# A change to a kernel

A Trainium2 kernel in raw Bass. Each change is traced through the code before it is run; then its result is given, and at the end why.

## The inputs

The reference program's inputs, by name, type and shape:

~~~text
x: float32 [16, 128, 128]
cond_1024: float32 [16, 128]
L0_cond_Wx: float32 [128, 512]
L0_cond_Wh: float32 [128, 512]
L0_cond_b: float32 [512]
L0_attn_Wq: float32 [128, 16, 64]
L0_attn_Wkv_down: float32 [128, 32]
L0_attn_Wk_up: float32 [32, 16, 64]
L0_attn_Wv_up: float32 [32, 16, 64]
L0_attn_Wout: float32 [16, 64, 128]
L0_cond2_Wz: float32 [256, 128]
L0_cond2_bz: float32 [128]
L0_cond2_Wr: float32 [256, 128]
L0_cond2_br: float32 [128]
L0_cond2_Wh: float32 [256, 128]
L0_cond2_bh: float32 [128]
L0_cond2_Wp: float32 [128, 128]
L0_cond2_bp: float32 [128]
L0_ffn_gate_w: float32 [8, 128]
L0_ffn_w1: float32 [8, 128, 512]
L0_ffn_b1: float32 [8, 512]
L0_ffn_w2: float32 [8, 512, 128]
L0_ffn_b2: float32 [8, 128]
~~~

## The kernel

This version passes the check below. Parts that the changes do not touch are left out, as marked.

~~~python
import numpy as np
import concourse.bass as bass
from concourse import mybir
from contextlib import ExitStack
B, T, D = 16, 128, 128
H, HD, LD = 16, 64, 32
E, F = 8, 512
GS = 8
TOK = GS * B
NG = T // GS
TB = 32
NBLK = T // TB
HQ = 128 // TB
HG = H // HQ
BQ = B // (TB // GS)
PAD = T * B
FC = F // 128
NEG = -1.0e30
SH = 256.0
SW = 256.0
SP = SH * SW
def build(nc, a, out):
# ... lines 23 to 25 left out
    ALU = mybir.AluOpType
    ACT = mybir.ActivationFunctionType
    AX = mybir.AxisListType
    ds = bass.ds
    ctx = ExitStack()
    with ctx:
        def sb(name, shape, dt=f32):
            return ctx.enter_context(nc.sbuf_tensor(name, shape, dt))
        def pb(name, shape, dt=f32):
            return ctx.enter_context(nc.psum_tensor(name, shape, dt))
        def sem(name):
            return ctx.enter_context(nc.semaphore(name))
# ... lines 38 to 64 left out
        Wvo = sb("Wvo", [128, HG, D])
# ... lines 66 to 80 left out
        still = sb("still", [128, 512], bf16)
# ... lines 82 to 94 left out
        P = sb("P", [128, BQ, HG, T])
        PTs = sb("PTs", [128, 2, HG, 128])
        rs = sb("rs", [128, HG])
        On = sb("On", [128, HG, LD])
        OT = sb("OT", [128, HG, BQ, TB])
# ... lines 100 to 126 left out
        acc = sb("acc", [128, 2, D])
        pL = [pb(f"pL{n}", [128, 4, GS, B]) for n in range(2)]
        p2 = pb("p2", [128, 512])
        p3 = pb("p3", [128, 512])
        p4 = pb("p4", [128, 512])
        p5 = pb("p5", [128, 512])
        p6 = pb("p6", [128, 512])
        p7 = pb("p7", [128, 512])
        pS = [p2, p3]
        pT, pQ, pO, pM = p4, p5, p6, p7
        pG = pL
        pHA, pHB, pY, pR = p2, p3, [p4, p5], p6
        loaded = sem("loaded")
        loaded2 = sem("loaded2")
        loaded3 = sem("loaded3")
        loaded_x = sem("loaded_x")
        stacked2 = sem("stacked2")
# ... lines 144 to 167 left out
        lat_done = sem("lat_done")
        q_done = sem("q_done")
        lat_staged = sem("lat_staged")
        lat_turned = sem("lat_turned")
# ... lines 172 to 181 left out
        rs_done = sem("rs_done")
        on_done = sem("on_done")
        ot_done = sem("ot_done")
# ... lines 185 to 198 left out
        route = sem("route")
# ... lines 200 to 205 left out
        l2b = sem("l2b")
        acc_done = sem("acc_done")
        stored = [sem(f"stored{n}") for n in range(2)]
        block = ctx.enter_context(nc.Block())
        def whole(t):
            return t[tuple(slice(None) for _ in t.shape)]
        LOADS = [(ident, "ident"), (ind32, "ind"), (gscale, "gscale"), (bias, "bias"), (h0T, "h0T"),
                 (lWx, "lWx"), (lWh, "lWh")]
# ... lines 214 to 218 left out
        CLEARED = [P, lT, qbd, latN, OT, stx, hidA, hidB, ghi, glo, acc, gates]
        NSET = len(CLEARED) + 7
        LAST = BQ * 4 * (NBLK - 1)
        SETG = 7
        SETD = 2 + 4 + 4 + 2 + 1
        SETA = 12
        ROUTE = 18
        @block.sync
        def _(sp):
            sp.sem_inc(stored[0], 16)
            for t, name in LOADS:
                sp.dma_start(whole(t), a[name]).then_inc(loaded, 16)
            for q in range(HQ):
                sp.dma_start(Wkvd[:, q, :], a["Wkvd"]).then_inc(loaded2, 16)
            sp.wait_ge(split, 1)
            for n in range(3):
                sp.dma_start(biasP[4 * n:4 * n + 4, :, :], whole(bpart[n])).then_inc(stacked, 16)
            for t, name in LOADS3[:-2]:
                sp.dma_start(whole(t), a[name]).then_inc(loaded3, 16)
            sp.wait_ge(split, 2)
            for n in range(3):
                sp.dma_start(b2P[n:n + 1, :], whole(b2part[n])).then_inc(stacked2, 16)
            for t, name in LOADS3[-2:]:
                sp.dma_start(whole(t), a[name]).then_inc(loaded3, 16)
            with sp.Fori(0, NG // 2) as i:
                for hf in range(2):
                    sp.wait_ge(acc_done, 16 * i + (8 * hf + 5) + 1)
                    sp.dma_start(out[ds(i * (2 * TOK) + hf * TOK, TOK), :], acc[:, 1 - hf, :]).then_inc(stored[1 - hf], 16)
            for hf in range(2):
                sp.wait_ge(acc_done, 8 * (NG + hf) + 5 + 1)
                sp.dma_start(out[(NG + hf) * TOK:(NG + hf + 1) * TOK, :], acc[:, 1 - hf, :]).then_inc(stored[1 - hf], 16)
            for n in range(2):
                sp.wait_ge(stored[n], 16 * (NG // 2 + 2 - n))
        @block.gpsimd
        def _(pool):
            pool.sem_inc(latn_done, 1)
            for t in CLEARED:
                pool.memset(whole(t), 0.0).then_inc(set_pool, 1)
            pool.memset(xT[:, PAD:], 0.0).then_inc(set_pool, 1)
            pool.memset(x1T[:, 0:TOK], 0.0).then_inc(set_pool, 1)
            pool.memset(x1T[:, TOK + PAD:], 0.0).then_inc(set_pool, 1)
            pool.memset(g8[:, 0:2 * GS, :], 0.0).then_inc(set_pool, 1)
            pool.memset(g8[:, 2 * GS + 1, :], SH / 2).then_inc(set_pool, 1)
            pool.memset(whole(ones3), 1.0).then_inc(set_pool, 1)
            pool.wait_ge(set_pool, NSET - 1)
            pool.memset(latN[:, :, LD:LD + 1], 1.0).then_inc(set_pool, 1)
            pool.wait_ge(loaded3, N3)
            pool.tensor_scalar(whole(w1hi), whole(w1), SW, None, ALU.mult).then_inc(w1_split, 1)
            pool.tensor_scalar(whole(w1), whole(w1), SW, None, ALU.mult).then_inc(w1_split, 1)
            pool.wait_ge(w1_split, 2)
            pool.tensor_tensor(whole(w1lo), whole(w1), whole(w1hi), ALU.subtract).then_inc(w1_split, 1)
            pool.wait_ge(w1_split, 3)
            for j in range(NBLK):
                rows = slice(TB * j, TB * (j + 1))
                with pool.Fori(0, 2) as i:
                    for hf in range(2):
                        turn = 2 * i + (4 * j + hf)
                        b0 = 2 * BQ * i + BQ * hf
                        pool.wait_ge(lat_done, 4 * (j + 1) + 1 + 1)
                        pool.wait_ge(lat_turned, turn + 1)
                        pool.tensor_copy(latS[rows, :, :],
                                         latT[rows, ds(b0, BQ), GS + TB * j:GS + TB * (j + 1)]).then_inc(lat_staged, 1)
                        pool.wait_ge(q_done, 4 * (j + 1) + 1 + 1)
                        for k in range(BQ):
                            if k == 2:
                                pool.wait_ge(lat_turned, turn + 1 + 1)
                                pool.tensor_copy(latN[rows, ds(b0, BQ), 0:LD], latR[rows, :, :]).then_inc(latn_done, 1)
                            pool.wait_ge(s_mm, BQ * turn + (k + 1))
                            for q in range(HQ - (j == NBLK - 1)):
                                r = slice(32 * q, 32 * q + 32)
                                pool.tensor_copy(qbd[r, k % 2, :, q, :], qT[r, j % 2, :, ds(b0 + k, 1), :]
                                                 .rearrange("p g o t -> p g (o t)")).then_inc(qbd_done, 1)
            def stage(G, off):
                pool.wait_ge(r_mm, 2 * G + 1)
                pool.tensor_copy(whole(stx), x1T[:, off]).then_inc(stx_done, 1)
            pool.wait_ge(x1_done, 4 * NBLK + 1)
            with pool.Fori(0, NG // 2) as i:
                for hf in range(2):
                    stage(2 * i + hf, ds(i * (2 * TOK) + hf * TOK, TOK))
            stage(NG, slice(NG * TOK, (NG + 1) * TOK))
        @block.tensor
        def _(pe):
            def mm(out, lhsT, rhs, start=False, stop=True):
                return nc.tensor.matmul(out, lhsT=lhsT, rhs=rhs, start=start, stop=stop, skip_group_check=True)
            def flat(t):
                return t.rearrange("p a b -> p (a b)")
            def keep_warm(n):
                for _ in range(n):
                    mm(pM[:, :], still[:, 0:128], still[:, :], start=True)
            pe.sem_inc(s_mm, 2)
            pe.sem_inc(pt_mm, BQ)
            for x in (r_mm, l1a, l1b, l2a, l2b):
                pe.sem_inc(x, 1)
            pe.wait_ge(set_still, 2)
            keep_warm(12)
            pe.wait_ge(loaded2, N2)
            for h in range(H):
                mm(p2[:, LD * h:LD * (h + 1)], WqT[:, h, :], WkT[:, h, :], start=True)
            for h in range(H):
                q, g = h % HQ, h // HQ
                last = mm(p3[32 * q:32 * q + 32, D * g:D * (g + 1)], WvT[:, h, :], Wout[:, h, :], start=True)
            last.then_inc(fold_mm, 1)
            pe.wait_ge(set_pool, NSET)
            pe.wait_ge(set_dve, SETD)
# ... lines 323 to 325 left out
            def l_fill(G, hf, g):
                if g == 0:
                    mm(pL[hf][:, :, :, :].rearrange("p g s b -> p (g s b)"), biasP[:, 0, :], ind[:, :], start=True)
                return mm(pL[hf][:, g, :, :].rearrange("p s b -> p (s b)"), lWx[:, g, :], xT[:, ds(G * TOK, TOK)])
            for g in range(4):
                l_fill(0, 0, g)
            def lat_q(turn, hf):
                src = h16[:, GS * (1 - hf):GS * (2 - hf), :].rearrange("p s b -> p (s b)")
                pe.wait_ge(l_h, GS * turn + 1)
                pe.wait_ge(lat_done, turn + 1)
                pe.wait_ge(q_done, turn + 1)
                mm(pM[:, 0:TOK], flat(Wkvd[:, :, :]), src, start=True).then_inc(lat_mm, 1)
                for g in range(HG):
                    last = mm(pQ[:, TOK * g:TOK * (g + 1)], flat(Wqk[:, HQ * g:HQ * (g + 1), :]), src, start=True)
                last.then_inc(q_mm, 1)
            def project(turn, bank=pO):
                pe.wait_ge(ot_done, BQ * turn + 1)
                if bank is pM:
                    pe.wait_ge(x1_done, turn)
                for g in range(HG):
                    last = mm(bank[:, 256:256 + TOK], Wvo[:, g, :], flat(OT[:, g, :, :]), start=(g == 0))
                last.then_inc(proj_mm, 1)
            def scores(n, k, L, b, last_block=False):
                if last_block:
                    pe.wait_ge(qbd_done, 3 * n + (LAST + 3))
                    pe.wait_ge(qbd_last, n - (LAST - 1))
                else:
                    pe.wait_ge(qbd_done, 4 * n + 4)
                pe.wait_ge(sub_done, n + 1)
                S = pS[k % 2]
                mm(S[:, :].rearrange("p (g t) -> p g t", g=HG)[:, :, L - TB:L], ident16[:, :],
                   cmask[:, :, :], start=True)
                for g in range(HG):
                    last = mm(S[:, T * g:T * g + L], flat(qbd[:, k % 2, g, :, :]),
                              latT[:, ds(b, 1), GS:GS + L].rearrange("p o t -> p (o t)"))
                last.then_inc(s_mm, 1)
            def turn_probs(n, k, L):
                pe.wait_ge(exp_done, n + 1)
                pe.wait_ge(pt_done, n + 1)
                for g in range(HG):
                    last = nc.tensor.transpose(pT[:, 128 * g:128 * (g + 1)], P[:, k, g, :], ident[:, :])
                last.then_inc(pt_mm, 1)
            def values(n, k, L, b, turn, last_block=False):
                pe.wait_ge(pt_done, n + 1 + 1)
                if k == 0:
                    pe.wait_ge(latn_done, turn + 1 + 1)
                    if not last_block:
                        pe.wait_ge(x1_done, turn + 1)
                pe.wait_ge(on_done, n + 1)
                for g in range(HG):
                    last = mm(pO[:, (LD + 1) * g:(LD + 1) * (g + 1)], PTs[0:L, k % 2, g, :],
                              latN[0:L, ds(b, 1), :].rearrange("p o c -> p (o c)"), start=(g == 0))
                last.then_inc(o_mm, 1)
            def attention(s, turn, L, b0):
                if s == 1:
                    project(turn)
                if 4 <= s <= 7:
                    values(BQ * turn + (s - 4), s - 4, L, b0 + (s - 4), turn)
                if 3 <= s <= 6:
                    turn_probs(BQ * turn + (s - 3), s - 3, L)
                if 1 <= s <= 4:
                    scores(BQ * turn + (s - 1), s - 1, L, b0 + (s - 1))
            FILLS = (2, 5, 6, 7)
            WARM = [[0, 4, 4, 5, 5, 4, 4, 5], [0, 1, 2, 2, 1, 2, 2, 3], [0, 1, 1, 1, 1, 2, 2, 3], [0, 0, 1, 1, 0, 1, 1, 3]]
            for p in range(NBLK):
                with pe.Fori(0, 2) as i:
                    for hf in range(2):
                        G = 2 * i + (4 * p + hf)
                        for s in range(GS):
                            pe.wait_ge(l_hi, GS * G + (s + 1))
                            for g in range(4):
                                mm(pL[hf][:, g, s, :], lWhi[:, g, :], hhi[:, :])
                                mm(pL[hf][:, g, s, :], lWlo[:, g, :], hhi[:, :])
                            pe.wait_ge(l_lo, GS * G + (s + 1))
                            for g in range(4):
                                last = mm(pL[hf][:, g, s, :], lWhi[:, g, :], hlo[:, :])
                            last.then_inc(l_gates, 1)
                            if s == 0:
                                lat_q(G, hf)
                            if p > 0:
                                attention(s, G - 4, TB * p, 2 * BQ * i + BQ * hf)
                            if s in FILLS:
                                l_fill(G + 1, 1 - hf, FILLS.index(s))
                            if s == 1:
                                pe.wait_ge(lat_done, G + 2)
                            if s > 0:
                                keep_warm(WARM[p][s])
            def last_attention(i, first, slots=BQ):
                for k in range(slots):
                    n = 4 * i + (LAST + k)
                    if slots == BQ:
                        scores(n, k, T, 4 * i + k, True)
                    else:
                        k += BQ
                    if slots < BQ and k == BQ or slots == BQ and not (first and k == 0):
                        turn_probs(n - 1, (k - 1) % BQ, T)
                    for _ in range(WARM_LAST):
                        mm(pQ[:, :], still[:, 0:128], still[:, :], start=True)
                    if slots == BQ and k == 2:
                        project(i + 4 * (NBLK - 1), pM)
                    if not (first and k < 2):
                        values(n - 2, (k - 2) % BQ, T, 4 * i + (k % BQ if slots < BQ else k) - 2, i + 4 * (NBLK - 1), True)
            WARM_LAST = 1
            lat_q(4 * NBLK, 0)
            pe.wait_ge(lat_done, 4 * NBLK + 1 + 1)
            pe.wait_ge(q_done, 4 * NBLK + 1 + 1)
            last_attention(0, True)
            with pe.Fori(1, 4) as i:
                last_attention(i, False)
            last_attention(4, False, 2)
            project(4 * NBLK, pM)
            def g_fill(G, hf, g):
                if g == 0:
                    mm(pG[hf][:, :, :, :].rearrange("p g s b -> p (g s b)"), biasP[:, 1, :], ind[:, :], start=True)
                return mm(pG[hf][:, g, :, :].rearrange("p s b -> p (s b)"), gWx[:, g, :], x1T[:, ds(G * TOK + TOK, TOK)])
            pe.wait_ge(x1_done, 4 * NBLK + 1)
            pe.wait_ge(set_gru, SETG + 1)
            pe.wait_ge(stacked2, 16 * 3)
            for g in range(3):
                g_fill(0, 0, g)
            mm(pY[1][:, :], ones3[:, :], b2P[:, 512:1024], start=True)
            mm(pHB[:, 0:2 * TOK], biasP[:, 1, :], ind[:, 0:2 * TOK], start=True).then_inc(opened, 1)
            pe.wait_ge(w1_split, 3)
            def route_x(G, hf):
                pe.wait_ge(route, ROUTE * G + 1)
                pe.wait_ge(stx_done, G + 1)
                mm(pR[:, 0:E], g8[:, GS * (1 - hf):GS * (2 - hf), :].rearrange("p s b -> p (s b)"), gateW[:, :],
                   start=True).then_inc(r_mm, 1)
                nc.tensor.transpose(pR[:, 128:256], stx[:, :], ident[:, :]).then_inc(r_mm, 1)
            def layer1(G, hf, e, half):
                bank, free, done = ((pHA, gelu_a, l1a), (pHB, gelu_b, l1b))[half]
                pe.wait_ge(free, E * G + (e + half) + 1)
                hi, lo = (t[:, GS * (1 - hf):GS * (2 - hf), :].rearrange("p s b -> p (s b)") for t in (ghi, glo))
                for c in range(2):
                    Y, cols = bank[:, TOK * c:TOK * (c + 1)], slice(128 * (2 * half + c), 128 * (2 * half + c + 1))
                    mm(Y, w1hi[:, e, cols], hi, start=(c == 0))
                    mm(Y, w1hi[:, e, cols], lo)
                    last = mm(Y, w1lo[:, e, cols], hi)
                last.then_inc(done, 1)
            def layer2(G, e, half, chunks=(0, 1)):
                hid, ready, done = ((hidA, gelu_a, l2a), (hidB, gelu_b, l2b))[half]
                Y = pY[e // 4]
                if half == 0 and e % 4 == 0 and 0 in chunks:
                    pe.wait_ge(acc_done, 8 * G + (e + 1) + 1)
                    mm(Y[:, :], ones3[:, :], b2P[:, 512 * (e // 4):512 * (e // 4) + 512], start=True)
                if 0 in chunks:
                    pe.wait_ge(ready, E * G + ((e + 1) % E + half) + 1)
                for c in chunks:
                    last = mm(Y[:, D * (e % 4):D * (e % 4 + 1)], hid[:, c, :], w2[:, e, 2 * half + c, :])
                if c == 1:
                    last.then_inc(done, 1)
            def gru_turn(i, hf, gru, experts, steps=GS):
                G = 2 * i + hf
                for s in range(steps):
                    if gru:
                        if s % 4 == 0:
                            pe.wait_ge(g_p, 2 * G + (s // 4 + 1))
                            W = gW1
                            for g in range(2):
                                last = mm(pG[hf][:, g, s, :], W[:, g, :], gp)
                        else:
                            W = gW2
# ... lines 488 to 492 left out
                            for g in range(2):
                                last = mm(pG[hf][:, g, s, :], gWhi[:, g, :], glo[:, GS * hf + s - 1, :])
                        last.then_inc(g_rz, 1)
                    if experts and s == 0:
                        pe.wait_ge(g_lo, GS * G + 1)
# ... lines 498 to 521 left out
        def _(act):
            A = nc.scalar.activation
# ... lines 524 to 542 left out
            A(Wqk[:, :, :].rearrange("p h c -> p (h c)"), p2[:, :], ACT.Copy, scale=1.0 / SH / HD ** 0.5).then_inc(set_act, 1)
            A(Wvo[:, :, :].rearrange("p g d -> p (g d)"), p3[:, :], ACT.Copy).then_inc(set_act, 1)
            def q_copy(turn, par, t0):
                act.wait_ge(q_mm, turn + 1)
                A(qT[:, ds(par, 1), :, :, ds(t0, GS)].rearrange("p o g b t -> p (o g) b t"), pQ[:, :].rearrange("p (g s b) -> p g b s", g=HG, b=B),
                  ACT.Copy).then_inc(q_done, 1)
            def exps(n, k, L):
                act.wait_ge(sub_done, n + 3)
                A(P[:, k, :, 0:L], P[:, k, :, 0:L], ACT.Exp).then_inc(exp_done, 1)
            def pt_copy(n, k, L):
                act.wait_ge(pt_mm, n + (BQ + 1))
                A(PTs[0:L, k % 2, :, :].rearrange("p g q -> p (g q)"), pT[0:L, :], ACT.Copy).then_inc(pt_done, 1)
            def last_query(n, k, b):
                act.wait_ge(s_mm, n + 1)
                r = slice(128 - 32, 128)
                A(qbd[r, k % 2, :, HQ - 1, :], qT[r, (NBLK - 1) % 2, :, ds(b, 1), :]
                  .rearrange("p g o t -> p g (o t)"), ACT.Copy).then_inc(qbd_last, 1)
            def last_attention(i, first, last):
                for k in range(BQ):
                    n = 4 * i + (LAST + k)
                    if not (first and k == 0):
                        exps(n - 1, (k - 1) % BQ, T)
                    if not (last and k == BQ - 1):
                        last_query(n + 1, k + 1, 4 * i + k + 1)
                    if not (first and k == 0):
                        pt_copy(n - 1, (k - 1) % BQ, T)
            for p in range(NBLK):
                with act.Fori(0, 2) as i:
                    for hf in range(2):
                        G = 2 * i + (4 * p + hf)
                        turn = 2 * i + (4 * p + hf - 4)
                        for s in range(GS):
                            act.wait_ge(l_gates, GS * G + (s + 1))
                            A(lT[:, 0:4, :], pL[hf][:, :, s, :], ACT.Tanh, scale=1.0 / SP).then_inc(l_tanh, 1)
                            act.wait_ge(l_c, GS * G + (s + 1))
                            A(lC[:, :], lT[:, 4, :], ACT.Tanh, scale=0.5).then_inc(l_tc, 1)
                            if s == 0 and hf == 0:
                                was, now = (p - 1) % 2, p % 2
                                q_copy(G, i * (now - was) + was, i * (GS - (TB - GS)) + (TB - GS))
                            if s == 0 and hf == 1:
                                q_copy(G, p % 2, 2 * GS * i)
                            if p > 0:
                                L = TB * p
                                if 2 <= s <= 5:
                                    exps(BQ * turn + (s - 2), s - 2, L)
                                if 3 <= s <= 6:
                                    pt_copy(BQ * turn + (s - 3), s - 3, L)
            q_copy(4 * NBLK, (NBLK - 1) % 2, TB - GS)
            act.wait_ge(q_done, 4 * NBLK + 1 + 1)
            last_query(LAST, 0, 0)
            last_attention(0, True, False)
            with act.Fori(1, 3) as i:
                last_attention(i, False, False)
            last_attention(3, False, True)
            exps(LAST + B - 1, BQ - 1, T)
            pt_copy(LAST + B - 1, BQ - 1, T)
            act.wait_ge(loaded3, N3)
            A(gW1[:, :, :], gWh[:, :, :], ACT.Copy, scale=0.5 * SP).then_inc(set_gru, 1)
# ... lines 601 to 607 left out
            def gelu(n, e, half, step):
                bank, hid, full, read, done = ((pHA, hidA, l1a, l2a, gelu_a), (pHB, hidB, l1b, l2b, gelu_b))[half]
                act.wait_ge(full, n + 1)
                act.wait_ge(read, step + 1)
                for c in range(2):
                    last = A(hid[:, c, :], bank[:, TOK * c:TOK * (c + 1)], ACT.Gelu,
                             bias=b1[:, e, 2 * half + c:2 * half + c + 1], scale=1.0 / SP)
                last.then_inc(done, 1)
            def gru_turn(i, hf, gru, experts, steps=GS):
                G = 2 * i + hf
                for s in range(steps):
# ... lines 619 to 621 left out
                    gelu(E * G + s, (s - 1) % E, 1, E * G + s)
                    if s == 2 and experts:
                        act.wait_ge(route, ROUTE * G + 4 + 1)
                        A(th[:, :], low[:, :], ACT.Tanh, scale=0.5).then_inc(th_done, 1)
                    if gru:
                        act.wait_ge(g_cand, GS * G + (s + 1))
                        A(gC[:, :], pG[hf][:, 2, s, :], ACT.Tanh, scale=1.0 / SP).then_inc(g_c, 1)
                    if experts:
                        gelu(E * G + (s + 1), s, 0, E * G + (s + 1))
                    if gru and s % 4 == 3:
                        act.wait_ge(g_prop, 2 * G + (s // 4 + 1))
                        A(gp, pG[hf][:, 3, s, :], ACT.Tanh, scale=1.0 / SP).then_inc(g_p, 1)
            A(th[:, :], still[:, 0:E], ACT.Gelu)
            act.wait_ge(opened, 1)
            with act.Fori(0, NG // 2) as i:
                for hf in range(2):
                    gru_turn(i, hf, True, True)
            gru_turn(NG // 2, 0, False, True)
            gru_turn(NG // 2, 1, False, False, 1)
        @block.vector
        def _(dve):
            V = nc.vector
            dve.sem_inc(sub_done, 2)
            for x in (lat_turned, lat_done, ot_done, on_done, acc_done, route):
                dve.sem_inc(x, 1)
            steps = [0]
            def link(ins):
                steps[0] += 1
                ins.then_inc(set_dve, 1)
                dve.wait_ge(set_dve, steps[0])
            def split3(x, res, parts):
                link(V.tensor_copy(whole(parts[0]), whole(x)))
                link(V.tensor_tensor(whole(res), whole(x), whole(parts[0]), ALU.subtract))
                link(V.tensor_copy(whole(parts[1]), whole(res)))
                link(V.tensor_tensor(whole(res), whole(res), whole(parts[1]), ALU.subtract))
                V.tensor_copy(whole(parts[2]), whole(res)).then_inc(split, 1)
            V.memset(whole(still), 0.0).then_inc(set_still, 1)
            V.memset(h16[:, 0:2 * GS - 1, :], 0.0).then_inc(set_still, 1)
            dve.wait_ge(loaded, N1)
# ... lines 661 to 667 left out
            split3(b2, b2res, b2part)
            link(V.tensor_copy(cmask[:, :, :], mask32[:, :].unsqueeze(1).to_broadcast([128, HG, TB])))
            for x in (l_hi, l_lo, l_h, g_lo):
                dve.sem_inc(x, 1)
            assert steps[0] == SETD
            dve.wait_ge(set_pool, NSET)
            def lat_copy(n):
                dve.wait_ge(lat_mm, n + 1)
                V.tensor_copy(latT[:, :, ds(n * GS, GS)],
                              pM[:, 0:TOK].rearrange("p (s b) -> p b s", b=B)).then_inc(lat_done, 1)
            def add_x(turn, off, bank=pO):
                dve.wait_ge(proj_mm, turn + 1)
                V.tensor_tensor(x1T[:, ds(off + TOK, TB * B)].rearrange("p (t b) -> p b t", b=B)[:, 0:BQ, :],
                                bank[:, 256:256 + TOK].rearrange("p (b t) -> p b t", b=BQ),
                                xT[:, ds(off, TB * B)].rearrange("p (t b) -> p b t", b=B)[:, 0:BQ, :],
                                ALU.add).then_inc(x1_done, 1)
            def S_of(k, L):
                return pS[k % 2][:, :].rearrange("p (g t) -> p g t", g=HG)[:, :, 0:L]
            def maximum(n, k, L):
                dve.wait_ge(s_mm, n + 3)
                V.tensor_reduce(mx[:, k % 2, :], S_of(k, L), AX.X, ALU.max).then_inc(mx_done, 1)
            def subtract(n, k, L):
                dve.wait_ge(mx_done, n + 1)
                dve.wait_ge(pt_mm, n + 1)
                V.tensor_tensor(P[:, k, :, 0:L], S_of(k, L),
                                mx[:, k % 2, :].unsqueeze(2).to_broadcast([128, HG, L]), ALU.subtract).then_inc(sub_done, 1)
            O = pO[:, 0:HG * (LD + 1)].rearrange("p (g c) -> p g c", g=HG)
            def normaliser(n):
                dve.wait_ge(o_mm, n + 1)
                V.reciprocal(rs[:, :].unsqueeze(2), O[:, :, LD:LD + 1]).then_inc(rs_done, 1)
            def normalise(n):
                dve.wait_ge(rs_done, n + 1)
                V.tensor_tensor(On[:, :, :], O[:, :, 0:LD], rs[:, :].unsqueeze(2).to_broadcast([128, HG, LD]),
                                ALU.mult).then_inc(on_done, 1)
            def turn_values(n, k, turn):
                dve.wait_ge(on_done, n + 1 + 1)
                if k == 0:
                    dve.wait_ge(proj_mm, turn + 1)
                V.transpose(OT[:, :, k, :], On[:, :, :]).then_inc(ot_done, 1)
            def turn_latents(turn, rows):
                dve.wait_ge(lat_staged, turn + 1)
                dve.wait_ge(latn_done, turn + 1)
                V.transpose(latR[rows, :, :], latS[rows, :, :]).then_inc(lat_turned, 1)
            for p in range(NBLK):
                rows = slice(TB * (p - 1), TB * p)
                with dve.Fori(0, 2) as i:
                    for hf in range(2):
                        G = 2 * i + (4 * p + hf)
                        turn = 2 * i + (4 * p + hf - 4)
                        for s in range(GS):
                            slot = GS * hf + s
                            dve.wait_ge(l_tanh, GS * G + (s + 1))
                            V.scalar_tensor_tensor(lP[:, :, :], lT[:, 0:2, :], 1.0, lT[:, 3:5, :], ALU.add, ALU.mult).then_inc(l_mul, 1)
                            V.tensor_scalar(oK[:, :], lT[:, 2, :], SH / 2, SH / 2, ALU.mult, ALU.add)
                            dve.wait_ge(l_mul, GS * G + (s + 1))
                            V.scalar_tensor_tensor(lT[:, 4, :], lP[:, 1, :], 0.5, lP[:, 0, :], ALU.mult, ALU.add).then_inc(l_c, 1)
                            if p > 0 and s >= 4:
                                normaliser(BQ * turn + (s - 4))
                            if p > 0 and 2 <= s <= 5:
                                subtract(BQ * turn + (s - 2), s - 2, TB * p)
                            dve.wait_ge(l_tc, GS * G + (s + 1))
                            V.tensor_tensor(hhi[:, :], oK[:, :], lC[:, :], ALU.mult).then_inc(l_hi, 1)
                            V.tensor_tensor(h16[:, slot, :], oK[:, :], lC[:, :], ALU.mult).then_inc(l_h, 1)
                            dve.wait_ge(l_h, GS * G + (s + 2))
# ... lines 732 to 734 left out
                            if p > 0:
                                L = TB * p
                                if s == 0:
                                    turn_latents(turn, rows)
                                if s == 1:
                                    if hf == 0:
                                        was = TB * B * (p - 2 if p > 1 else NBLK) + 3 * BQ
                                        now = TB * B * (p - 1) + BQ
                                        add_x(turn, i * (now - was) + was)
                                    else:
                                        add_x(turn, i * (2 * BQ) + TB * B * (p - 1))
                                n, m = BQ * turn + (s - 1), BQ * turn + (s - 4)
                                if s >= 4:
                                    normalise(m)
                                if 1 <= s <= 4:
                                    maximum(n, s - 1, L)
                                if s >= 4:
                                    turn_values(m, s - 4, turn)
            def last_attention(i, first, slots=BQ):
                turn = i + 4 * (NBLK - 1)
                off = TB * B * (NBLK - 1)
                for k in range(slots):
                    n = 4 * i + (LAST + k)
                    if slots == BQ and k == 0:
                        turn_latents(turn, slice(TB * (NBLK - 1), TB * NBLK))
                    if slots == BQ and k == 3:
                        add_x(turn, off - TB * B + 3 * BQ if first else 4 * i + (off - BQ), pM)
                    if not (first and k < 3):
                        normaliser(n - 3)
                        normalise(n - 3)
                        turn_values(n - 3, (k - 3) % BQ, turn)
                    if slots == BQ:
                        maximum(n, k, T)
                        subtract(n, k, T)
            lat_copy(4 * NBLK)
            last_attention(0, True)
            with dve.Fori(1, 4) as i:
                last_attention(i, False)
            last_attention(4, False, 3)
            add_x(4 * NBLK, TB * B * (NBLK - 1) + 3 * BQ, pM)
            dve.wait_ge(set_gru, SETG)
            V.tensor_tensor(gWlo[:, :, :], gW2[:, 0:2, :], gWhi[:, :, :], ALU.subtract).then_inc(set_gru, 1)
            def routing(G, hf, s, late):
                li, lj = lg[:, :].unsqueeze(2).to_broadcast([128, E, E]), lg[:, :].unsqueeze(1).to_broadcast([128, E, E])
                ops = [
                    (0, 1, lambda: V.tensor_copy(lg[:, :], pR[:, 0:E])),
                    (0, 1, lambda: V.tensor_copy(xn[:, :], pR[:, 128:256])),
                    (0, 1, lambda: V.tensor_reduce(lmax[:, :], lg[:, :], AX.X, ALU.max)),
                    (1, 0, lambda: V.tensor_scalar(low[:, :], lg[:, :], lmax[:, 0:1], None, ALU.subtract)),
                    (1, 1, lambda: V.tensor_tensor(eq[:, :, :], lj, li, ALU.is_equal)),
                    (1, 1, lambda: V.tensor_tensor(gt[:, :, :], lj, li, ALU.is_gt)),
                    (2, 0, lambda: V.tensor_tensor(eq[:, :, :], eq[:, :, :], tri[:, :, :], ALU.mult)),
                    (2, 1, lambda: V.tensor_tensor(gt[:, :, :], gt[:, :, :], eq[:, :, :], ALU.add)),
                    (2, 1, lambda: V.tensor_reduce(rank[:, :], gt[:, :, :], AX.X, ALU.add)),
                    (3, 0, lambda: V.tensor_scalar(den[:, :], th[:, :], -1.0, 1.0, ALU.mult, ALU.add)),
                    (3, 1, lambda: V.reciprocal(den[:, :], den[:, :])),
                    (3, 1, lambda: V.scalar_tensor_tensor(ex[:, :], th[:, :], 1.0, den[:, :], ALU.add, ALU.mult)),
                    (4, 0, lambda: V.tensor_reduce(sums[:, 0:1], ex[:, :], AX.X, ALU.add)),
                    (4, 1, lambda: V.scalar_tensor_tensor(picked[:, :], rank[:, :], 2.0, ex[:, :], ALU.is_lt, ALU.mult)),
                    (4, 1, lambda: V.tensor_reduce(sums[:, 1:2], picked[:, :], AX.X, ALU.add)),
                    (4, 1, lambda: V.scalar_tensor_tensor(sums[:, 2:3], sums[:, 0:1], 1.0e-9, sums[:, 1:2], ALU.mult, ALU.add)),
                    (5, 0, lambda: V.reciprocal(sums[:, 3:4], sums[:, 2:3])),
                    (5, 0, lambda: V.tensor_scalar(gates[:, hf, :], picked[:, :], sums[:, 3:4], None, ALU.mult)),
                ]
                assert len(ops) == ROUTE
                for at, (step, when, op) in enumerate(ops):
                    if (step, when) != (s, late):
                        continue
                    if at == 0:
                        dve.wait_ge(r_mm, 2 * G + 2 + 1)
                    if at == 9:
                        dve.wait_ge(th_done, G + 1)
                    dve.wait_ge(route, ROUTE * G + at + 1)
                    op().then_inc(route, 1)
            def combine(i, hf, slot, s):
                G = 2 * i + hf
                e = (s - 5) % E
                Y = pY[e // 4][:, :].rearrange("p (e d) -> p e d", e=4)
                if s in (1, 5):
                    dve.wait_ge(l2b, E * G + {1: 2, 5: 6}[s])
                if s == 5:
                    dve.wait_ge(stored[hf], 16 * i + 16)
                    dve.wait_ge(route, ROUTE * G + ROUTE + 1)
                old = xn[:, :] if e == 0 else acc[:, slot, :]
                dve.wait_ge(acc_done, 8 * G + (s + 1))
                V.scalar_tensor_tensor(acc[:, slot, :], Y[:, e % 4, :], gates[:, slot, e:e + 1], old,
                                       ALU.mult, ALU.add).then_inc(acc_done, 1)
            def gru_turn(i, hf, gru, experts, steps=GS):
                G = 2 * i + hf
# ... lines 824 to 856 left out
def kernel(**inputs):
# ... lines 858 to 893 left out
    for name, v in arrays.items():
        v = np.ascontiguousarray(v)
        given[f"in_{name}"] = v
        aps[name] = nc.dram_tensor(f"in_{name}", v.shape, mybir.dt.from_np(v.dtype), kind="ExternalInput").ap()
    out = nc.dram_tensor("out", ((NG + 2) * TOK, D), mybir.dt.float32, kind="ExternalOutput").ap()
# ... lines 899 to 903 left out
~~~

## The check

Each version is built for the chip and then run in the instruction-level simulator with its race detector on. The run must end, and the outputs must be finite and agree with the reference within bounds. A version can fail by a data race, a semaphore race, a deadlock, NaN or inf, wrong values, a read of memory that it has not written, or a refusal by the build. The simulator fills memory that was never written with NaN and refuses most reads of bytes that still belong to an earlier tile.

## Change 1, to the kernel above

~~~diff
--- before.py
+++ after.py
@@ -222,7 +222,11 @@
         SETG = 7
         SETD = 2 + 4 + 4 + 2 + 1
         SETA = 12
+        VALUES = [(), (), (), (), (), (0,), (1,), (2, 3)]
         ROUTE = 18
+        def O_of(k):
+            at = HG * (LD + 1) * (k % 2)
+            return pO[:, at:at + HG * (LD + 1)].rearrange("p (g c) -> p g c", g=HG)
         @block.sync
         def _(sp):
             sp.sem_inc(stored[0], 16)
@@ -343,7 +347,7 @@
                 if bank is pM:
                     pe.wait_ge(x1_done, turn)
                 for g in range(HG):
-                    last = mm(bank[:, 256:256 + TOK], Wvo[:, g, :], flat(OT[:, g, :, :]), start=(g == 0))
+                    last = mm(bank[:, 384:384 + TOK], Wvo[:, g, :], flat(OT[:, g, :, :]), start=(g == 0))
                 last.then_inc(proj_mm, 1)
             def scores(n, k, L, b, last_block=False):
                 if last_block:
@@ -373,20 +377,20 @@
                         pe.wait_ge(x1_done, turn + 1)
                 pe.wait_ge(on_done, n + 1)
                 for g in range(HG):
-                    last = mm(pO[:, (LD + 1) * g:(LD + 1) * (g + 1)], PTs[0:L, k % 2, g, :],
+                    last = mm(O_of(k)[:, g, :], PTs[0:L, k % 2, g, :],
                               latN[0:L, ds(b, 1), :].rearrange("p o c -> p (o c)"), start=(g == 0))
                 last.then_inc(o_mm, 1)
             def attention(s, turn, L, b0):
                 if s == 1:
                     project(turn)
-                if 4 <= s <= 7:
-                    values(BQ * turn + (s - 4), s - 4, L, b0 + (s - 4), turn)
+                for k in VALUES[s]:
+                    values(BQ * turn + k, k, L, b0 + k, turn)
                 if 3 <= s <= 6:
                     turn_probs(BQ * turn + (s - 3), s - 3, L)
                 if 1 <= s <= 4:
                     scores(BQ * turn + (s - 1), s - 1, L, b0 + (s - 1))
-            FILLS = (2, 5, 6, 7)
-            WARM = [[0, 4, 4, 5, 5, 4, 4, 5], [0, 1, 2, 2, 1, 2, 2, 3], [0, 1, 1, 1, 1, 2, 2, 3], [0, 0, 1, 1, 0, 1, 1, 3]]
+            FILLS = (0, 2, 3, 5)
+            WARM = [[0, 4, 4, 5, 5, 4, 4, 5], [0, 0, 2, 1, 2, 1, 1, 2], [0, 0, 2, 1, 2, 1, 1, 2], [0, 0, 1, 0, 1, 1, 1, 2]]
             for p in range(NBLK):
                 with pe.Fori(0, 2) as i:
                     for hf in range(2):
@@ -583,10 +587,10 @@
                                 q_copy(G, p % 2, 2 * GS * i)
                             if p > 0:
                                 L = TB * p
+                                if 3 <= s <= 6:
+                                    pt_copy(BQ * turn + (s - 3), s - 3, L)
                                 if 2 <= s <= 5:
                                     exps(BQ * turn + (s - 2), s - 2, L)
-                                if 3 <= s <= 6:
-                                    pt_copy(BQ * turn + (s - 3), s - 3, L)
             q_copy(4 * NBLK, (NBLK - 1) % 2, TB - GS)
             act.wait_ge(q_done, 4 * NBLK + 1 + 1)
             last_query(LAST, 0, 0)
@@ -642,7 +646,8 @@
         def _(dve):
             V = nc.vector
             dve.sem_inc(sub_done, 2)
-            for x in (lat_turned, lat_done, ot_done, on_done, acc_done, route):
+            dve.sem_inc(on_done, 2)
+            for x in (lat_turned, lat_done, ot_done, acc_done, route):
                 dve.sem_inc(x, 1)
             steps = [0]
             def link(ins):
@@ -678,7 +683,7 @@
             def add_x(turn, off, bank=pO):
                 dve.wait_ge(proj_mm, turn + 1)
                 V.tensor_tensor(x1T[:, ds(off + TOK, TB * B)].rearrange("p (t b) -> p b t", b=B)[:, 0:BQ, :],
-                                bank[:, 256:256 + TOK].rearrange("p (b t) -> p b t", b=BQ),
+                                bank[:, 384:384 + TOK].rearrange("p (b t) -> p b t", b=BQ),
                                 xT[:, ds(off, TB * B)].rearrange("p (t b) -> p b t", b=B)[:, 0:BQ, :],
                                 ALU.add).then_inc(x1_done, 1)
             def S_of(k, L):
@@ -691,16 +696,15 @@
                 dve.wait_ge(pt_mm, n + 1)
                 V.tensor_tensor(P[:, k, :, 0:L], S_of(k, L),
                                 mx[:, k % 2, :].unsqueeze(2).to_broadcast([128, HG, L]), ALU.subtract).then_inc(sub_done, 1)
-            O = pO[:, 0:HG * (LD + 1)].rearrange("p (g c) -> p g c", g=HG)
-            def normaliser(n):
+            def normaliser(n, k):
                 dve.wait_ge(o_mm, n + 1)
-                V.reciprocal(rs[:, :].unsqueeze(2), O[:, :, LD:LD + 1]).then_inc(rs_done, 1)
-            def normalise(n):
+                V.reciprocal(rs[:, :].unsqueeze(2), O_of(k)[:, :, LD:LD + 1]).then_inc(rs_done, 1)
+            def normalise(n, k):
                 dve.wait_ge(rs_done, n + 1)
-                V.tensor_tensor(On[:, :, :], O[:, :, 0:LD], rs[:, :].unsqueeze(2).to_broadcast([128, HG, LD]),
+                V.tensor_tensor(On[:, :, :], O_of(k)[:, :, 0:LD], rs[:, :].unsqueeze(2).to_broadcast([128, HG, LD]),
                                 ALU.mult).then_inc(on_done, 1)
             def turn_values(n, k, turn):
-                dve.wait_ge(on_done, n + 1 + 1)
+                dve.wait_ge(on_done, n + 2 + 1)
                 if k == 0:
                     dve.wait_ge(proj_mm, turn + 1)
                 V.transpose(OT[:, :, k, :], On[:, :, :]).then_inc(ot_done, 1)
@@ -721,8 +725,6 @@
                             V.tensor_scalar(oK[:, :], lT[:, 2, :], SH / 2, SH / 2, ALU.mult, ALU.add)
                             dve.wait_ge(l_mul, GS * G + (s + 1))
                             V.scalar_tensor_tensor(lT[:, 4, :], lP[:, 1, :], 0.5, lP[:, 0, :], ALU.mult, ALU.add).then_inc(l_c, 1)
-                            if p > 0 and s >= 4:
-                                normaliser(BQ * turn + (s - 4))
                             if p > 0 and 2 <= s <= 5:
                                 subtract(BQ * turn + (s - 2), s - 2, TB * p)
                             dve.wait_ge(l_tc, GS * G + (s + 1))
@@ -743,13 +745,12 @@
                                         add_x(turn, i * (now - was) + was)
                                     else:
                                         add_x(turn, i * (2 * BQ) + TB * B * (p - 1))
-                                n, m = BQ * turn + (s - 1), BQ * turn + (s - 4)
-                                if s >= 4:
-                                    normalise(m)
                                 if 1 <= s <= 4:
-                                    maximum(n, s - 1, L)
-                                if s >= 4:
-                                    turn_values(m, s - 4, turn)
+                                    maximum(BQ * turn + (s - 1), s - 1, L)
+                                for k in VALUES[s]:
+                                    normaliser(BQ * turn + k, k)
+                                    normalise(BQ * turn + k, k)
+                                    turn_values(BQ * turn + k, k, turn)
             def last_attention(i, first, slots=BQ):
                 turn = i + 4 * (NBLK - 1)
                 off = TB * B * (NBLK - 1)
@@ -760,8 +761,8 @@
                     if slots == BQ and k == 3:
                         add_x(turn, off - TB * B + 3 * BQ if first else 4 * i + (off - BQ), pM)
                     if not (first and k < 3):
-                        normaliser(n - 3)
-                        normalise(n - 3)
+                        normaliser(n - 3, (k - 3) % BQ)
+                        normalise(n - 3, (k - 3) % BQ)
                         turn_values(n - 3, (k - 3) % BQ, turn)
                     if slots == BQ:
                         maximum(n, k, T)
~~~

### Trace

1. The diff, hunk by hunk.
 - Setup: adds `VALUES` (steps 5, 6, 7, 7 for k = 0, 1, 2, 3) and `O_of(k)`, a view of `pO` at column 132*(k%2).
 - `project`: output columns move from 256:384 to 384:512 of `pO` or `pM`.
 - `values`: writes `O_of(k)`.
 - `attention`: values move from steps 4..7 to `VALUES`. `FILLS` and `WARM` change.
 - ScalarE: `pt_copy` precedes `exps` within a step.
 - VectorE: `on_done` is seeded with 2 instead of 1, and `add_x` reads 384:512.
 - `normaliser` and `normalise` take k, and `turn_values` waits for `on_done` n+3.
 - VectorE step loop: the early `normaliser` is removed, and all three operations follow `maximum` per `VALUES`.
 - Final block: k is passed as (k-3)%BQ.

2. Sizes and constants. HG=4 and LD+1=33 give 132 columns per half. The halves are 0:132 and 132:264, and the projection is 384:512. A bank holds 512 fp32, so nothing goes out of bounds and no bytes overlap. BQ = 16/(32/8) = 4. Parity of k equals parity of n because n = 4*turn+k. In the final block `values(n - 2, (k - 2) % BQ...)` and `normaliser(n - 3, (k - 3) % BQ)` address the same half for the same n. `O_of` is defined before every engine body, so the name resolves.

3. Does `start=(g == 0)` damage the other half? It clears bits over the whole bank, not data. Products g=1..3 do not accumulate onto earlier products; they find clear bits and overwrite. The projection restarts with its own g=0, and then adds within the same columns. PE issues these groups whole, one after another, so no open group is cut.

4. `FILLS = (0, 2, 3, 5)`. At step 0 of turn G, `l_fill(G+1, 1-hf, 0)` rewrites all of `pL[1-hf]`. ScalarE last read that bank in step 7 of turn G-1. PE has passed `pe.wait_ge(l_hi, GS * G + (s + 1))`. With the seed of 1, that is GS*G real increments, so `hhi` of that step 7 was made from `lC`, after its tanh. The read is over. For G=0, `pL[1]` is untouched. All four fills still precede turn G+1. `xT` and the constants are read exactly as before.

5. `WARM` only writes `pM`. At s=1, PE waits `lat_done` G+2 before any warming, and step 0 never warms. Lines 732 to 734 are left out, but the printed guard is unchanged.

6. Does the ScalarE swap lock? At s=5 `pt_copy(2)` needs `turn_probs(2)` on PE at s=5. That follows `values(0)`, and needs `exp_done` for 2, given by ScalarE at s=4. `values(0)` needs `pt_copy(0)`, from s=3, and `latn_done`, whose Pool work depends on earlier `s_mm` and on `lat_turned` from step 0. Then `exps(3)` waits for `subtract(3)`, issued by VectorE before its `l_tc` wait of s=5; ScalarE gave `l_tc` earlier anyway. No cycle arises.

7. `PTs` has two slots. `pt_copy(2)` overwrites slot 0, read by `values(0)`, which now runs at s=5. PE order at s=5 is `values(0)`, then `turn_probs(2)`, and `pt_copy(2)` waits on the latter's `pt_mm`. Matmuls complete in program order, so the read is finished. At s=6 the pair is `values(1)`, then `turn_probs(3)`. At the next turn `turn_probs(0)` comes at s=3, after both values of s=7. This is safe.

8. VectorE at s=7 runs k=2 then k=3. `rs` is rewritten by normaliser(3) after `turn_values(2)` waited `on_done` n+3, that is 2 seeds plus n+1 completions, so normalise(2) is complete. `On` is rewritten by normalise(3), which waits for `rs_done` of a reciprocal queued behind the transpose on a strict FIFO engine. `OT` slot 0 still waits for `proj_mm`. Neither buffer gives a finding.

9. Does the second seed lock or loosen? `values(n)` waits `on_done >= n+1`; with 2 seeds this needs n-1 real completions, through normalise(n-2). For n=0 and n=1 it passes at once. n=2 needs normalise(0), done at s=5. n=3 needs normalise(1), done at s=6. There is no hang. The former order of `values(n)` after normalise(n-1) is dropped. The bytes are different halves, but `pO` is a single bank on the same 128 partitions.

10. Is the neighbour read ordered some other way? For k=1 at s=6, PE has waited `l_lo` of step 6, which VectorE produces after its s=5 wait for normalise(0). It is ordered. For k=2 at s=7 the same chain covers normalise(1). For k=0 of the next turn, `project` waits `ot_done`, which covers normalise(3), and `values(0)` waits `x1_done`.

11. For k=3 at s=7, take n=3. PE runs `values(2)` and then `values(3)` with no matrix step between. `values(3)` waits `pt_done` (ScalarE, s=6) and `on_done >= 4`, met by normalise(1). VectorE waits `dve.wait_ge(o_mm, n + 1)` for n=2, already true when `values(2)` ends, and reads `pO[:, 0:132]` columns. PE's write of `pO[:, 132:264]` is ordered neither before nor after that reciprocal. VectorE reaches it only after `l_tc` of step 7, so PE is probably done by then, but no semaphore says so: `l_gates` was incremented before both values.

12. The final block, steady trip, m. PE `values(m)` comes after `turn_probs(m+1)`, which needs `exp_done` for m+1 and so `subtract(m+1)`. VectorE issues that before normaliser(m-1), which is in its next slot. So `values(m)` implies normalise(m-2) only. Normaliser(m-1) needs `o_mm` of `values(m-1)` only. With m=50: `on_done >= 51` is 49 completions, n=0..48, and normalise(49) reads columns 132:264 while `values(50)` may write 0:132. This is again unordered, in every slot of this block. The first pair, m=48, is covered because `subtract(48)` follows normalise(47).

13. Do disjoint columns excuse it? The Trainium skill's PSUM page states that TensorE and VectorE on one bank and quadrant at once collide, even on disjoint columns, and that the guard must be by bank or quadrant. All four quadrants are touched here by both engines. The passing code guarded this bank that way: `values` for k=0 waits `x1_done`, though the projection columns never overlapped the value columns. The check counts a bank conflict as a data race.

14. Other moves. `add_x` and `project` agree on 384:512 in both banks. `pM[:, 384:512]` in the final block is guarded by `x1_done` and `proj_mm` as before. After the final block, `route` and expert code use `pO` only as `pR` (p6), behind `x1_done` of the last `add_x`, which follows all normalises.

15. Weighing. Values, space, `PTs`, fills and wait counts close. What remains is the single-bank double buffer: TensorE writes one half while VectorE may read the other, first at step 7 of a turn with p=1, then throughout the final block. Likely timing keeps the accesses apart, so a detector that looks only at bytes or at actual overlap could accept it. By order alone the bank access is unguarded, and the forecast is a data race of the bank kind.

Verdict before the run: it fails with a data race (chance of passing: 40 in 100).

### Result

The version failed with a data race.

~~~text
PsumBankConflict: PSUM bank conflict (core 0): PE WRITE(p6) and the earlier DVE READ(p6) both use PSUM bank 6, partitions 0-31, and nothing orders them: the earlier instruction is DVE instruction #262 and engine PE is only synchronized with DVE instructions through #260.
Prior Instruction I-6754 : DVE TensorTensor wait:S[rs_done]>=R[DVE_tmp_6680] out=[dt.float32@On_set:[[128, 128], [1, 128]]] in=[dt.float32@p6_set:[[512, 128], [33, 4], [1, 32]], dt.float32@rs_set:[[4, 128], [1, 4], [0, 32]]] op=AluOpType.mult  update:S[on_done]++1
Current Instruction I-2206 :  PE Matmult out=[dt.float32@p6_set+132:[[512, 128], [1, 33]]] in=[dt.float32@latN_set:R[PE_tmp_2204][[528, 32], [1, 33]], dt.float32@PTs_set+512:[[1024, 32], [1, 128]]] start_tensor_calc=True stop_tensor_calc=True tile_size=(32, 128) tile_position=(0, 0) 
~~~

## Trying a fix

PE writes `p6` at column 132; DVE #262, a `normalise`, read columns from 0. The pair is `normalise(0)` of step 5 and `values(1)` of step 6. Step 10 calls it ordered, but `l_hi` and `l_lo` are seeded with 1, so PE at step 6 has only step 5's products, issued before that reciprocal and `normalise`. That fits #260. For `values(3)`, `on_done` would cover `normalise(1)`, leaving more than two instructions to `normalise(2)`. The seed of 2 set it off: `pe.wait_ge(on_done, n + 1)` now counts n-1 completions. Steps 11 and 12 find the same slip elsewhere. A repair must put `normalise(n-1)` before `values(n)`. One wait in `values` serves every call, and both halves, the schedule and the seed stay.

~~~diff
--- before.py
+++ after.py
@@ -376,5 +376,5 @@
                     if not last_block:
                         pe.wait_ge(x1_done, turn + 1)
-                pe.wait_ge(on_done, n + 1)
+                pe.wait_ge(on_done, n + 2)
                 for g in range(HG):
                     last = mm(O_of(k)[:, g, :], PTs[0:L, k % 2, g, :],
~~~

With two seeds, n+2 means n completions, through `normalise(n-1)`; n=0 passes at once. The new risk is a lock at step 7, where `values(3)` awaits `normalise(2)`. That needs `values(2)` and step 7's gates, both issued earlier by PE, so no cycle forms. The final block regains its former order. A fault in the moved fills or in left-out lines could still show, but the printed waits cover those, so a pass is likely. Chance of passing: 91 in 100.

The patched version passed the check.

The run confirms that the added order ends the conflict; the patched version was not run on a chip. The patch cures the fault. It gives up the overlap of `values(n)` with `normalise(n-1)` that the looser wait let through; the moved steps stay, and no run tested them alone. "A repair must put `normalise(n-1)` before `values(n)`" is too strict: while both halves share `pO`, the two accesses need an order, which could also be the reverse one, and halves in different banks would need none between them. That #260 is the last product of step 5 rests on left-out lines.

## Why change 1 failed

The deciding rule comes from the message and from the Trainium skill's PSUM page: TensorE and VectorE in one bank and quadrant at once collide even on disjoint columns. Before the change `on_done` was seeded with 1, so the wait in `values` covered `normalise(n-1)`. A chip is exposed whenever the two overlap in time (not run).

The trace in hindsight. Steps 9 and 13 decided it: the looser wait and the bank rule.

Step 10 is false: "PE has waited `l_lo` of step 6, which VectorE produces after its s=5 wait for normalise(0)". "The same chain covers normalise(1)" is false too: at s=7 it ends at step 6's `l_lo`, and `on_done` for n=2 covers only normalise(0).

Step 15 is false: "first at step 7"; the order already fails at s=6.

Step 12's "in every slot of this block" is false, and so is step 15's "throughout the final block". In the slots with k == 2, `project` waits `ot_done` for BQ * turn real transposes just before `values`. That covers normalise(m-1) for m = 48, 52, 56 and 60.

Step 11's k=3 pair and step 12's other pairs, such as m=50, are real by the code, but no message showed them; the patched version's wait orders them all. The result settles step 15's doubt: the detector goes by order per bank, not by bytes.

To carry over. When a PSUM result is double-buffered and a semaphore seed is raised to allow one more in flight, check that the two buffers lie in different banks or quadrants, or that a wait still orders the two engines' accesses, and subtract the seed from every wait before claiming that another semaphore orders the neighbours.
